# A change to a kernel

A Trainium2 kernel in raw Bass. Each change is traced through the code before it is run; then its result is given, and at the end why.

## The inputs

From the reference program:

~~~python
kernel_name = 'mk_metaformer_d2_conv_nhwc768_r2_d189d4'
~~~

The reference program's inputs, by name, type and shape:

~~~text
x: float32 [1, 32, 32, 384]
L0_conv_qkv_w: float32 [384, 1152]
L0_conv_qkv_b: float32 [1152]
L0_conv_proj_w: float32 [384, 384]
L0_conv_proj_b: float32 [384]
L0_conv_rel_pos_h: float32 [63, 32]
L0_conv_rel_pos_w: float32 [63, 32]
L0_ffn_Wr: float32 [384, 8]
L0_ffn_br: float32 [8]
L0_ffn_Wgu: float32 [8, 384, 768]
L0_ffn_bgu: float32 [8, 768]
L0_ffn_Wd: float32 [8, 384, 384]
L0_ffn_bd: float32 [8, 384]
L1_conv_w_qkv: float32 [640, 384]
L1_conv_w_out: float32 [384, 384]
L1_ffn_Wg_s: float32 [1, 384, 768]
L1_ffn_Wu_s: float32 [1, 384, 768]
L1_ffn_Wd_s: float32 [1, 768, 384]
L1_ffn_Wg_r: float32 [8, 384, 768]
L1_ffn_Wu_r: float32 [8, 384, 768]
L1_ffn_Wd_r: float32 [8, 768, 384]
L1_ffn_W_router: float32 [384, 8]
L1_ffn_expert_bias: float32 [8]
~~~

## The kernel

This version passes the check below. Parts that the changes do not touch are left out, as marked.

~~~python
from contextlib import ExitStack
import concourse.bass as bass
from concourse import mybir
F32 = mybir.dt.float32
F32R = mybir.dt.float32r
I32 = mybir.dt.int32
U32 = mybir.dt.uint32
ACT = mybir.ActivationFunctionType
ALU = mybir.AluOpType
AX = mybir.AxisListType
P = 128
GRID = 32
T = GRID * GRID
NT = T // P
C = 384
KC = C // P
D = 32
G = P // D
QK_SCALE = D ** -0.5
REL_SCALE = D ** 0.5
BANK = 512
HALF = T // BANK
WIN = 7
MASKED = -float(2 ** 100)
E = 8
TOP = 2
ALPHA, LIMIT = 1.702, 7.0
ROUTED_BLOCKS = (TOP * T + E * (P - 1)) // P
REL = 2 * GRID - 1
class Steps:
    def __init__(self, eng, sem):
        self.eng, self.sem, self.n, self.off = eng, sem, 0, None
    def value(self):
        return self.n if self.off is None else self.off + self.n
    def wait(self, ins):
        self.n += 1
        ins.then_inc(self.sem, 1)
        self.eng.wait_ge(self.sem, self.value())
    def enter(self, turn, per_turn):
        self.first, self.per = self.n, per_turn
        self.off = turn * per_turn
    def leave(self, turns):
        assert self.n - self.first == self.per
        self.off = None
        self.n = self.first + self.per * turns
class Moe:
    def __init__(self, layer, inner):
        self.layer, self.I = layer, inner
        self.IC = inner // P
        self.blocks = ROUTED_BLOCKS
        self.blocks_before = layer * ROUTED_BLOCKS
def build(nc, x, qkv_w, qk_b, v_b, proj_w, proj_b, rel_both, Wr0, br0, Wgu0, bgu0, Wd0, bd0,
          w_qkv1, w_out1, Wg_s, Wu_s, Wd_s, Wg_r, Wu_r, Wd_r, Wr1, br1, out):
    ctx = ExitStack()
    base = [nc.sbuf_base + (-nc.sbuf_base) % 64]
    top = [0]
    def sb(name, shape, dt=F32):
        size = 2 if dt == mybir.dt.bfloat16 else 4
        for n in shape[1:]:
            size *= n
        t = nc.alloc_sbuf_tensor_at(name, shape, dt, offset=base[0])
        base[0] += size + (-size) % 64
        top[0] = max(top[0], base[0])
        return t
    moes = [Moe(0, 384), Moe(1, 768)]
    with ctx:
        def sem(name):
            return ctx.enter_context(nc.semaphore(name))
        X = sb("X", [P, NT, C])
        Xn = sb("Xn", [P, NT, C])
        expS = nc.alloc_sbuf_tensor_at("expS", [P, 4, 2 * BANK], F32, offset=base[0] - 4 * NT * C)
# ... lines 72 to 75 left out
        before = sb("before", [P, P])
# ... lines 77 to 117 left out
        V = sb("V", [P, NT, C])
# ... lines 119 to 123 left out
        QKA = sb("QKA", [P, 2, 2, G, T], F32R)
        QA, KA = QKA[:, :, 0], QKA[:, :, 1]
        QKB = sb("QKB", [P, 2, 2, G, T], F32R)
        assert base[0] <= nc.sbuf_usable_end, base[0]
        part = {}
# ... lines 129 to 136 left out
        base[0] = parts_base
# ... lines 138 to 157 left out
        base[0] = shared_base
# ... lines 159 to 164 left out
        PS = ctx.enter_context(nc.psum_tensor("PS", [P, 8, BANK], F32))
        xs = nc.dram_tensor("block_rows_in", [ROUTED_BLOCKS * P, C], F32, kind="Internal").ap()
        ys = nc.dram_tensor("block_rows_out", [ROUTED_BLOCKS * P, C], F32, kind="Internal").ap()
        key_rows = nc.dram_tensor("key_rows", [P, T], F32, kind="Internal").ap()
        zero_rows = nc.dram_tensor("zero_rows", [2 * D, T], F32, kind="Internal").ap()
        mask_rows = nc.dram_tensor("mask_rows", [P, T], F32, kind="Internal").ap()
        part_rows = {name: nc.dram_tensor(f"rows_{name}", [KC, P, T], F32, kind="Internal").ap() for name in part}
# ... lines 172 to 192 left out
        parts_stored = sem("parts_stored")
        a_in = [sem("a_in0"), sem("a_in1")]
        b_in = [sem("b_in0"), sem("b_in1")]
# ... lines 196 to 198 left out
        max_done = sem("max_done")
        nmax_psum = sem("nmax_psum")
        nmax_act = sem("nmax_act")
        score_psum = sem("score_psum")
        exp_done = sem("exp_done")
        pv_done = sem("pv_done")
# ... lines 205 to 242 left out
        A_DMAS = [[16, 7, 6], [18, 3, 2]]
        B_DMAS = [[5, 5, 4], [4, 2, 1]]
        W_LOAD = [16 * 4, 16 * 3]
        W_BEFORE = [0, E * W_LOAD[0]]
        PARTS_STORED = [8, 11]
        def placed(dmas, layer, c):
            return 16 * sum(dmas[la][ch] for la in range(2) for ch in range(KC)
                            if (la, ch) <= (layer, c) and ch % 2 == c % 2)
        HI_JOBS = 16 + KC * HALF
        JOBS = [2 * KC * HALF + 16, (KC + 1) * HALF]
        def jobs(layer):
            q = [("q", c, h) for c in range(KC) for h in range(HALF)]
            k = [("k", c, h) for c in range(KC if layer == 0 else 1) for h in range(HALF)]
            rel = [("relh", n, 0) for n in range(8)] + [("relw", n, 0) for n in range(8)]
            every = q + k[:HALF] + rel + k[HALF:] if layer == 0 else k + q
            assert len(every) == JOBS[layer]
            return every
        def by_act(kind):
            return kind == "q"
        def units(layer):
            out = []
            for half in range(HALF):
                for kt in range(NT):
                    lo, hi = (0, NT - 1) if layer == 0 else (kt - 1, kt + 1)
                    lo, hi = max(lo, 4 * half), min(hi, 4 * half + 3)
                    if lo <= hi:
                        out.append((half, kt, (lo - 4 * half) * P, (hi + 1 - 4 * half) * P))
            return out
        def rel_views(kind, half, a, bank):
            src = PS[:, bank, 0:4 * KC * GRID].rearrange("p (r c n) -> p c r n", r=4, c=KC)
            if kind == "relh":
                return part[f"rh_{half}"][:, :, a * P:(a + 1) * P].rearrange("p c (r n) -> p c r n", r=4), src
            return part[f"rw_{half}"][:, :, :].rearrange("p c (n r) -> p c r n", r=GRID)[:, :, 4 * a:4 * a + 4, :], src
        U = [len(units(0)), len(units(1))]
        PV_BEFORE = [0, KC * U[0]]
        TILES = G * NT
        def keys_of(layer, qt):
            return (0, T) if layer == 0 else (max(qt - 1, 0) * P, min(qt + 2, NT) * P)
        def tiles_at(layer, u):
            return range(TILES * u // U[layer], TILES * (u + 1) // U[layer])
        for layer in range(2):
            assert tiles_at(layer, U[layer] // 2)[0] == TILES // 2
        FIRST, TURNS = 2, (ROUTED_BLOCKS - 2 - 3) // 4
        LAST = FIRST + 4 * TURNS
        def all_blocks(eng, step):
            for b in range(FIRST):
                step(b, b % 4, 4)
            with eng.Fori(0, TURNS) as i:
                for n in range(4):
                    step(i * 4 + (FIRST + n), (FIRST + n) % 4, 4)
            for b in range(LAST, ROUTED_BLOCKS):
                step(b, b % 4, ROUTED_BLOCKS - 1 - b)
        def evacuated(eng, layer, n):
            done = jobs(0) if layer else []
            mine = done + jobs(layer)[:n + 1]
            kind = jobs(layer)[n][0]
            count = sum(by_act(j[0]) == by_act(kind) for j in mine)
            eng.wait_ge(job_act if by_act(kind) else job_dve, count)
        def flat(bank, banks):
            return PS[:, bank:bank + banks, :].rearrange("p b n -> p (b n)")
        @block.sync
        def _(sp):
            x_view = x.rearrange("(t p) c -> p t c", p=P)
            for n in range(4):
                sp.dma_start(X[:, 2 * n:2 * n + 2, :], x_view[:, 2 * n:2 * n + 2, :]).then_inc(x_in[n], 16)
            sp.dma_start(router_w[:, 0], Wr0.rearrange("(k p) e -> p k e", p=P)).then_inc(const_in, 16)
            sp.dma_start(router_w[:, 1], Wr1.rearrange("(k p) e -> p k e", p=P)).then_inc(const_in, 16)
            sp.dma_start(router_b[:, 0], br0.partition_broadcast(P)).then_inc(const_in, 16)
            sp.dma_start(router_b[:, 1], br1.partition_broadcast(P)).then_inc(const_in, 16)
            for layer in range(2):
# ... lines 313 to 327 left out
                if layer == 0:
# ... lines 329 to 333 left out
                    sp.wait_ge(const_stored, 16 * 4)
                parts = part if layer == 0 else part1
                stored = [PARTS_STORED[0] if layer else 0]
                def store(name, lo, hi):
                    sp.dma_start(part_rows[name][lo:hi].rearrange("c p t -> p c t"),
                                 parts[name][:, lo:hi, :].bitcast(F32)).then_inc(parts_stored, 16)
                    stored[0] += 1
                def last_job(kind, a):
                    evacuated(sp, layer, max(n for n, j in enumerate(jobs(layer)) if j[0] == kind and j[1] <= a))
                placing = {}
                def place(dst, src, done):
                    sp.dma_start(dst.bitcast(F32), src).then_inc(done, 16)
                    placing[done.name] = placing.get(done.name, 0) + 1
                def place_heads(dst, name, c, done):
                    order = "(g p) t -> p g t" if name[0] in "qk" else "(p g) t -> p g t"
                    place(dst, part_rows[name][c].rearrange(order, g=G), done)
                def place_direct(dst, name, done):
                    for g in range(G):
                        rows = slice(D * g, D * g + D) if name[0] in "qk" else slice(g, P, G)
                        place(dst[:, g, :], parts[name][rows, 0, :].bitcast(F32), done)
                def place_same(dst, rows, done):
                    place(dst, rows.rearrange("p (a t) -> p a t", a=1).broadcast_to([rows.shape[0], G, T]), done)
                def check(done, dmas):
                    assert placing.pop(done.name) == dmas
# ... lines 358 to 385 left out
                if layer == 0:
# ... lines 387 to 390 left out
                    store("rh_hi", 0, KC)
                    sp.wait_ge(parts_stored, 16 * stored[0])
                    for dst, name in ((QA[0:D, 0], "q_hi"), (QA[3 * D:P, 0], "q_lo"), (QA[D:2 * D, 0], "rh_hi")):
                        place_heads(dst, name, 0, done)
# ... lines 395 to 419 left out
                assert stored[0] == PARTS_STORED[layer]
                sp.wait_ge(a_in[0], placed(A_DMAS, layer, 0))
                sp.wait_ge(parts_stored, 16 * stored[0])
                place_b(0)
                place_a(1)
                sp.wait_ge(v_psum, NT * (layer + 1))
                place_b(1)
                sp.wait_ge(pv_done, PV_BEFORE[layer] + U[layer])
                place_a(2)
                place_b(2)
                m = moes[layer]
                if layer == 0:
                    sp.wait_ge(pv_done, PV_BEFORE[0] + KC * U[0])
                    sp.dma_start(Wqkv[:, :, 0:C + 2 * P], w_qkv1.rearrange("(k p) n -> p k n", p=P)).then_inc(wqkv_in[1], 16)
                def load(b, place):
                    sp.dma_start(xb[:, place, :], xs[bass.ds(b * P, P), :]).then_inc(xb_in[place], 16)
                def step(b, place, more):
                    if more >= 4:
                        sp.wait_ge(bT_psum, b + (m.blocks_before + 1))
                        load(b + 4, place)
                    sp.wait_ge(y_dve, b + (m.blocks_before + 1))
                    sp.dma_start(ys[bass.ds(b * P, P), :], yb[:, place % 2, :]).then_inc(y_stored[place % 2], 16)
                sp.wait_ge(scattered, 16 * TOP * NT * (layer + 1))
                for b in range(4):
# ... lines 444 to 451 left out
        def _(pool):
# ... lines 453 to 461 left out
            for g in range(G):
                rows = slice(D * g, D * g + D)
                st.wait(pool.tensor_scalar(relh_bd[rows, :, g], rel_t[rows, 0, :], REL_SCALE, None, ALU.mult))
                st.wait(pool.tensor_scalar(relw_bd[rows, :, g], rel_t[rows, 1, :], REL_SCALE, None, ALU.mult))
            pool.sem_inc(rel_ready, 1)
            st.wait(pool.memset(ones[:, :], 1.0))
            st.wait(pool.affine_select(out=before[:, :], in_=ones[:, :], compare_op=ALU.is_gt, fill=0.0,
                                       base=0, pattern=[[1, P]], channel_multiplier=-1))
            st.wait(pool.iota(iota_e[:, :], pattern=[[1, E]], base=0, channel_multiplier=0,
                              allow_small_or_imprecise_dtypes=True))
            st.wait(pool.iota(iota_blk[:, :], pattern=[[1, 32]], base=0, channel_multiplier=0,
                              allow_small_or_imprecise_dtypes=True))
            st.wait(pool.iota(thresholds[:, :], pattern=[[P, 8]], base=0, channel_multiplier=0,
                              allow_small_or_imprecise_dtypes=True))
            st.wait(pool.memset(thresholds[:, 0:1], -1.0))
# ... lines 477 to 497 left out
            for layer in range(2):
# ... lines 499 to 503 left out
                m = moes[layer]
                pool.wait_ge(pv_done, PV_BEFORE[layer] + KC * U[layer])
                def load_weights(gate_up, down, dst_gu, dst_d, done):
                    for n, src in enumerate(gate_up):
                        width = 2 * m.I // len(gate_up)
                        pool.dma_start(dst_gu[:, :, n * width:(n + 1) * width],
                                       src.rearrange("(k p) n -> p k n", p=P)).then_inc(done, 16)
                    pool.dma_start(dst_d, down.rearrange("(k p) n -> p k n", p=P)).then_inc(done, 16)
                def expert(e, slot):
                    one = lambda w: w[bass.ds(e, 1)].rearrange("a k n -> (a k) n")
                    gate_up, down = ([Wg_r, Wu_r], Wd_r) if layer else ([Wgu0], Wd0)
                    load_weights([one(w) for w in gate_up], one(down), Wgu[layer][:, slot], Wd[layer][:, slot], w_in)
                    if layer == 0:
                        pool.dma_start(bgu[:, slot, :], bgu0[bass.ds(e, 1)].rearrange("a n -> (a n)").partition_broadcast(P)).then_inc(w_in, 16)
                        pool.dma_start(bd[:, slot, :], bd0[bass.ds(e, 1)].rearrange("a n -> (a n)").partition_broadcast(P)).then_inc(w_in, 16)
                if layer:
                    load_weights([Wg_s, Wu_s], Wd_s, shared_gu[:, :, :], shared_d[:, :, :], shared_in)
# ... lines 521 to 526 left out
                for k in range(TOP):
                    for t in range(NT):
                        pool.indirect_dma_start(
                            xs[:, :], bass.IndirectOffsetOnAxis(ap=row_i[:, k, t:t + 1], axis=0),
                            Xn[:, t, :], None).then_inc(scattered, 16)
                pool.wait_ge(tables_ready, layer + 1)
                with pool.Fori(2, E) as q:
                    done = pool.value_load(end_i[layer][0:1, bass.ds(q, 1)], min_val=1, max_val=m.blocks)
                    pool.wait_ge(w_in, (q * W_LOAD[layer] + W_BEFORE[layer]))
                    pool.wait_ge(y_dve, done + m.blocks_before)
# ... lines 537 to 539 left out
                for t in range(NT):
                    if t >= 4 or layer:
                        pool.wait_ge(added, NT * layer + max(t - 3, 0))
                    for k in range(TOP):
                        pool.indirect_dma_start(
                            got[:, t % 4, k, :], None, ys[:, :],
                            bass.IndirectOffsetOnAxis(ap=row_i[:, k, t:t + 1], axis=0)).then_inc(got_in[t % 4], 16)
        @block.scalar
        def _(act):
            def ln_and_transposes(n):
                def root(half):
                    act.wait_ge(var_ready, 2 * n + half + 1)
                    tiles = slice(NT // 2 * half, NT // 2 * (half + 1))
                    act.activation(std[:, tiles], var_eps[:, tiles], ACT.Sqrt).then_inc(std_ready, 1)
                def copy(half, kc):
                    act.wait_ge(xT_psum, 6 * n + 3 * half + kc + 1)
                    act.activation(XnT[:, kc, half * BANK:(half + 1) * BANK], PS[:, 3 * half + kc, :],
                                   ACT.Copy).then_inc(xT_act, 1)
                root(0)
                if n % 2:
                    root(1)
                for kc in range(KC):
                    copy(0, kc)
                if n % 2 == 0:
                    root(1)
                copy(1, 0)
            for layer in range(2):
                ln_and_transposes(2 * layer)
                act.wait_ge(wqkv_in[layer], 16 * (5 if layer == 0 else 1))
                for n, (kind, a, b) in enumerate(jobs(layer)):
                    act.wait_ge(job_psum, JOBS[0] * layer + n + 1)
                    bank = n % 8
                    cols = slice(b * BANK, (b + 1) * BANK)
                    if kind == "q":
                        if layer == 0:
                            act.activation(q32[:, a, cols], PS[:, bank, :], ACT.Identity, bias=qk_bias[:, a:a + 1]).then_inc(job_act, 1)
                        else:
                            act.activation(q32[:, a, cols], PS[:, bank, :], ACT.Copy).then_inc(job_act, 1)
                        continue
                    if kind == "k":
                        if layer == 0:
                            act.activation(part["k_hi"][:, a, cols], PS[:, bank, :], ACT.Identity,
                                           bias=qk_bias[:, KC + a:KC + a + 1]).then_inc(hi_act, 1)
                        else:
                            act.activation(part["k_hi"][:, a, cols], PS[:, bank, :], ACT.Copy).then_inc(hi_act, 1)
                        continue
                    dst, src = rel_views(kind, "hi", a, bank)
                    act.activation(dst, src, ACT.Copy).then_inc(hi_act, 1)
                base = PV_BEFORE[layer]
                def chunk_exps(c, first):
                    n = c + KC * layer
                    act.wait_ge(nmax_psum, n + 1)
                    for g in range(G):
                        last = act.activation(QKB[3 * D:P, bass.ds(c % 2, 1), 0, g, :].rearrange("p a n -> p (a n)"),
                                              PS[D * g:D * g + D, 4:6, :].rearrange("p b n -> p (b n)"), ACT.Copy)
                    last.then_inc(nmax_act, 1)
                    def unit_exps(unit, par, lo, hi, skip):
                        for pair in range(2):
                            done = c * (2 * U[layer]) + unit * 2 + (2 * base + pair + 1)
                            act.wait_ge(score_psum, done)
                            if pair == 0 and not skip:
                                act.wait_ge(pv_done, c * U[layer] + unit + (base - 1))
                            act.activation(expS[:, 2 * par + pair, :].rearrange("p (b n) -> p b n", b=2)[:, :, lo:hi],
                                           PS[:, 2 * pair:2 * pair + 2, lo:hi], ACT.Exp, scale=QK_SCALE).then_inc(exp_done, 1)
                    if layer == 0:
                        if first:
                            unit_exps(0, 0, 0, BANK, True)
                            unit_exps(1, 1, 0, BANK, True)
                        with act.Fori(1 if first else 0, U[0] // 2) as i:
                            unit_exps(i * 2, 0, 0, BANK, False)
                            unit_exps(i * 2 + 1, 1, 0, BANK, False)
                    else:
                        for unit, (half, kt, lo, hi) in enumerate(units(1)):
                            unit_exps(unit, unit % 2, lo, hi, False)
                act.wait_ge(parts_stored, 16 * PARTS_STORED[layer])
                if layer == 0:
                    chunk_exps(0, True)
                with act.Fori(1 if layer == 0 else 0, KC) as c:
                    chunk_exps(c, False)
                m = moes[layer]
                ln_and_transposes(2 * layer + 1)
                act.wait_ge(gap_ready, layer + 1)
                act.activation(weight[:, 1, :], gap[:, :], ACT.Exp).then_inc(exp_gap, 1)
                o = m.blocks_before
                if layer:
                    for n in range(HALF * m.IC):
                        act.wait_ge(shared_psum, n + 1)
                        if n >= 2:
                            act.wait_ge(shared_hid, n - 1)
                        act.activation(shared_gate[:, n % 2, :], PS[:, 2 * (n % 3), :], ACT.Silu).then_inc(shared_silu, 1)
                def copy_xT(b, par):
                    act.wait_ge(bT_psum, b + (o + 1))
                    if not (isinstance(b, int) and b < 2):
                        act.wait_ge(gu_psum, b + (o - 1))
                    act.activation(xbT[:, par].rearrange("p k n -> p (k n)"), PS[:, 6, 0:C], ACT.Copy).then_inc(bT_act, 1)
                def gate(b, par):
                    if layer:
                        act.wait_ge(gu_psum, b + (o + 1))
                    else:
                        act.wait_ge(pre_dve, b + 1)
                    if not (isinstance(b, int) and b < 2):
                        act.wait_ge(hid_done, b + (o - 1))
                    if layer:
                        act.activation(gated[:, par, 0:m.I], flat(3 * par, 3)[:, 0:m.I], ACT.Silu).then_inc(gate_act, 1)
                    else:
                        act.activation(gated[:, par, 0:m.I], pre[:, par, 0:m.I], ACT.Sigmoid, scale=ALPHA).then_inc(gate_act, 1)
                def copy_hT(b, par):
                    act.wait_ge(hT_psum, b + (o + 1))
                    if not (isinstance(b, int) and b < 2):
                        act.wait_ge(y_psum, b + (o - 1))
                    act.activation(hidT[:, par, 0:3].rearrange("p k n -> p (k n)"),
                                   PS[:, 3 * par, 0:3 * P], ACT.Copy).then_inc(hT_copied, 1)
                def step(b, place, more):
                    par = place % 2
                    copy_hT(b, par)
                    if more >= 2:
                        copy_xT(b + 2, par)
                    if more >= 1:
                        gate(b + 1, 1 - par)
                copy_xT(0, 0)
# ... lines 660 to 663 left out
        def _(dve):
            st = Steps(dve, dve_step)
            def normalise(n, half, eps):
                tiles = range(NT // 2 * half, NT // 2 * (half + 1))
                ts = slice(tiles[0], tiles[-1] + 1)
                for t in tiles:
                    last = dve.bn_aggr(mv[:, t, :], stats[:, t, :])
                st.wait(last)
                dve.tensor_scalar(var_eps[:, ts], mv[:, ts, 1], eps, None, ALU.add).then_inc(var_ready, 1)
                dve.wait_ge(std_ready, 2 * n + half + 1)
                st.wait(dve.reciprocal(rstd[:, ts], std[:, ts]))
                for t in tiles:
                    dve.tensor_scalar(Xn[:, t, :], X[:, t, :], mv[:, t, 0:1], rstd[:, t:t + 1],
                                      ALU.subtract, ALU.mult).then_inc(xn_ready, 1)
            def copy_transposes(n):
                for kc in (1, 2):
                    dve.wait_ge(xT_psum, 6 * n + 3 + kc + 1)
                    dve.tensor_copy(XnT[:, kc, BANK:2 * BANK], PS[:, 3 + kc, :]).then_inc(xT_dve, 1)
            def statistics(t, sem, count):
                dve.wait_ge(sem, count)
                last = dve.bn_stats(stats[:, t, :], X[:, t, :])
                if t % (NT // 2) == NT // 2 - 1:
                    st.wait(last)
            for layer in range(2):
# ... lines 688 to 721 left out
                def values(t, bank):
                    dve.wait_ge(v_psum, t + (NT * layer + 1))
                    width = C if layer == 0 else P
                    dst = V[:, bass.ds(t, 1), 0:width].rearrange("p a n -> p (a n)")
                    if layer == 0:
                        dve.tensor_tensor(dst, PS[:, bank, 0:width], v_bias[:, :], ALU.add).then_inc(v_done, 1)
                    else:
                        dve.tensor_copy(dst, PS[:, bank, 0:width]).then_inc(v_done, 1)
                def maxima(c, part):
                    with dve.Fori(0, TILES // 2 // NT) as i:
                        for qt in range(NT):
                            t = i * NT + (part * TILES // 2 + qt)
                            dve.wait_ge(max_psum, t + (TILES * (KC * layer + c) + 1))
                            lo, hi = keys_of(layer, qt)
                            if c == 0:
# ... lines 737 to 740 left out
                            dve.tensor_reduce(nmax[:, c, bass.ds(t, 1)], src, axis=AX.X if layer and c else AX.XY,
                                              op=ALU.max, negate=True).then_inc(max_done, 1)
                            if c == 0 and qt % G == 0:
                                n = qt // G
# ... lines 745 to 749 left out
                for c in range(KC):
                    for half in range(HALF):
                        if c + 1 < KC:
                            maxima(c + 1, half)
                        dve.wait_ge(pv_done, PV_BEFORE[layer] + U[layer] * c + U[layer] // 2 * (half + 1))
                        if layer or c or half:
                            dve.wait_ge(normalised, HALF * (KC * layer + c) + half)
# ... lines 757 to 787 left out
                dve.wait_ge(exp_gap, layer + 1)
                st.wait(dve.tensor_scalar(weight[:, 0, :], weight[:, 1, :], 1.0, None, ALU.add))
                st.wait(dve.reciprocal(weight[:, 0, :], weight[:, 0, :]))
                st.wait(dve.tensor_tensor(weight[:, 1, :], weight[:, 1, :], weight[:, 0, :], ALU.mult))
                dve.wait_ge(rank_psum, layer + 1)
                rank = PS[:, 7, 0:NT * E].rearrange("p (t e) -> p t e", e=E)
                count = PS[:, 7, NT * E:2 * NT * E].rearrange("p (t e) -> p t e", e=E)
                st.wait(dve.tensor_copy(tile_cum[0][:, :, :], count))
                for r, shift in enumerate((1, 2, 4)):
                    src, dst = tile_cum[r], tile_cum[r + 1]
# ... lines 798 to 806 left out
                st.wait(dve.tensor_tensor(start_row[:, :], blk_cum[3][:, :], blk_cum[0][:, :], ALU.subtract))
                st.wait(dve.tensor_scalar(start_row[:, :], start_row[:, :], float(P), None, ALU.mult))
                st.wait(dve.tensor_tensor(place[:, :, :], tile_cum[3][:, :, :], tile_cum[0][:, :, :], ALU.subtract))
                st.wait(dve.tensor_tensor(place[:, :, :], place[:, :, :], rank, ALU.add))
# ... lines 811 to 820 left out
                st.wait(dve.tensor_reduce(ord_f[:, 0:nr], blk_ge[:, 0:nr], axis=AX.X, op=ALU.add))
                st.wait(dve.tensor_scalar(ord_f[:, 0:nr], ord_f[:, 0:nr], float(E - 1), None, ALU.min))
                dve.tensor_copy(end_i[layer][:, 2:E], blk_cum[3][:, 0:E - 2])
                st.wait(dve.tensor_copy(ord_i[layer][:, 0:nr], ord_f[:, 0:nr]))
# ... lines 825 to 835 left out
                def copy_hT(b, par):
                    dve.wait_ge(hT_psum, b + (o + 1))
                    if not (isinstance(b, int) and b < 2):
                        dve.wait_ge(y_psum, b + (o - 1))
                    dve.tensor_copy(hidT[:, par, 3:6].rearrange("p k n -> p (k n)"),
                                    PS[:, 3 * par + 1, 0:3 * P]).then_inc(hT_copied, 1)
                def hidden(b, par):
                    I = m.I
# ... lines 844 to 854 left out
                    st.wait(dve.tensor_tensor(pre[:, par, 0:2 * I], flat(3 * par, 2)[:, 0:2 * I],
                                              bgu[:, bass.ds(s, 1), :].rearrange("p a n -> p (a n)"), ALU.add))
                    st.wait(dve.tensor_scalar(pre[:, par, 0:I], pre[:, par, 0:I], LIMIT, None, ALU.min))
                    dve.tensor_scalar(pre[:, par, I:2 * I], pre[:, par, I:2 * I], LIMIT, -LIMIT, ALU.min, ALU.max).then_inc(pre_dve, 1)
                    dve.wait_ge(gate_act, b + 1)
# ... lines 860 to 864 left out
                def stored_before(b, par):
                    return b * 8 + (layer * 16 * ((m.blocks + 1 - par) // 2) - 8 * par)
                def copy_y(b, par):
                    if layer == 0:
                        q = dve.value_load(ord_i[layer][0:1, bass.ds(b, 1)], min_val=0, max_val=E - 1)
                    dve.wait_ge(y_psum, b + (o + 1))
                    if layer or not (isinstance(b, int) and b < 2):
                        dve.wait_ge(y_stored[par], stored_before(b, par))
                    if layer:
                        dve.tensor_copy(yb[:, par, :], PS[:, 7, 0:C]).then_inc(y_dve, 1)
                    else:
                        dve.tensor_tensor(yb[:, par, :], PS[:, 7, 0:C],
                                          bd[:, bass.ds(q % 2, 1), :].rearrange("p a n -> p (a n)"), ALU.add).then_inc(y_dve, 1)
                def step(b, place, more):
                    par = place % 2
                    if layer:
                        copy_hT(b, par)
                    if more >= 1:
                        hidden(b + 1, 1 - par)
                    copy_y(b, par)
# ... lines 885 to 909 left out
        def _(pe):
            pe.wait_ge(ident_ready, 1)
            def transposes(n):
                for half in range(HALF):
                    if n % 2:
                        pe.wait_ge(proj_dve, NT * (n // 2) + 3 * (half + 1))
                    for kc in range(KC):
                        for t in range(4 * half, 4 * half + 4):
                            pe.wait_ge(xn_ready, NT * n + t + 1)
                            last = pe.transpose(PS[:, 3 * half + kc, (t % 4) * P:(t % 4 + 1) * P], Xn[:, t, kc * P:(kc + 1) * P], ident[:, :])
                        last.then_inc(xT_psum, 1)
                pe.wait_ge(xT_act, 4 * (n + 1))
                pe.wait_ge(xT_dve, 2 * (n + 1))
            for layer in range(2):
# ... lines 924 to 926 left out
                for n, (kind, a, b) in enumerate(jobs(layer)):
# ... lines 928 to 930 left out
                    if kind in ("q", "k"):
                        col = (0 if kind == "q" else k_col) + a * P
                        for kc in range(KC):
                            last = pe.matmul(PS[:, bank, :], Wqkv[:, kc, col:col + P], XnT[:, kc, b * BANK:(b + 1) * BANK],
                                             start=kc == 0, stop=kc == KC - 1)
                    else:
                        if a == 0 and kind == "relh":
                            evacuated(pe, layer, HALF * KC - 1)
                            pe.wait_ge(rel_ready, 1)
                        table = relh_bd if kind == "relh" else relw_bd
                        for r in range(4):
                            i = 4 * a + r
                            rhs = (q32[:, :, i * GRID:(i + 1) * GRID] if kind == "relh" else
                                   q32[:, :, :].rearrange("p c (h w) -> p c h w", w=GRID)[:, :, :, i])
                            last = pe.matmul(PS[:, bank, r * KC * GRID:(r + 1) * KC * GRID].rearrange("p (c n) -> p c n", c=KC),
                                             table[:, i:i + GRID, :].rearrange("p j g -> p (j g)"), rhs, start=r == 0, stop=r == 3, skip_group_check=True)
                    last.then_inc(job_psum, 1)
                njobs = len(jobs(layer))
                for n in range(njobs - 8, njobs):
                    evacuated(pe, layer, n)
                def values(t):
                    if t >= 2:
                        pe.wait_ge(v_done, NT * layer + t - 1)
                    for kc in range(KC):
                        last = pe.matmul(PS[:, 6 + t % 2, 0:v_width], XnT[:, kc, t * P:(t + 1) * P],
                                         Wqkv[:, kc, v_col:v_col + v_width], start=kc == 0, stop=kc == KC - 1)
                    last.then_inc(v_psum, 1)
                def max_tile(c, t):
                    g, qt = t // NT, t % NT
                    number = TILES * (KC * layer + c) + t
                    lo, hi = keys_of(layer, qt)
                    if c == 0:
                        bank = 2 * (t % 3)
                        if t >= 3:
                            pe.wait_ge(max_done, number - 2)
                    else:
                        bank = 4 if layer == 0 else 4 + qt % 2
                        pe.wait_ge(max_done, number if layer == 0 or t == 0 else number - 1)
                    for k0 in range(lo, hi, BANK):
                        k1 = min(k0 + BANK, hi)
                        last = pe.matmul(PS[:, bank + (k0 - lo) // BANK, 0:k1 - k0], QA[:, c % 2, g, qt * P:(qt + 1) * P],
                                         KA[:, c % 2 if layer == 0 else 0, g, k0:k1], start=True, stop=True)
                    last.then_inc(max_psum, 1)
                def maxima_rows(c):
                    pe.wait_ge(max_done, TILES * (KC * layer + c + 1))
                    for qt in range(NT):
                        for g in range(G):
                            col = NT * g + qt
                            last = pe.matmul(PS[D * g:D * g + D, 4 + qt // 4, (qt % 4) * P:(qt % 4 + 1) * P],
                                             nmax[:, c, col:col + 1].broadcast_to([P, D]), ident[:, :],
                                             start=qt % 4 == 0, stop=qt % 4 == 3, skip_group_check=True)
                    last.then_inc(nmax_psum, 1)
                    pe.wait_ge(nmax_act, KC * layer + c + 1)
                def scores(c, u, pair):
                    half, kt, lo, hi = units(layer)[u]
                    use = 2 * (PV_BEFORE[layer] + U[layer] * c + u) + pair
                    if use >= 2:
                        pe.wait_ge(exp_done, use - 1)
                    for j in range(2):
                        g = 2 * pair + j
                        ks, keys = c % 2 if layer == 0 else 0, slice(kt * P, (kt + 1) * P)
                        queries = slice(half * BANK + lo, half * BANK + hi)
                        pe.matmul(PS[:, 2 * pair + j, lo:hi], KA[:, ks, g, keys], QA[:, c % 2, g, queries],
                                  start=True, stop=False)
                        last = pe.matmul(PS[:, 2 * pair + j, lo:hi], QKB[:, ks, 1, g, keys], QKB[:, c % 2, 0, g, queries],
                                         start=False, stop=True)
                    last.then_inc(score_psum, 1)
                def probabilities(u, g):
                    half, kt, lo, hi = units(layer)[u]
                    return expS[:, 2 * (u % 2) + g // 2, (g % 2) * BANK + lo:(g % 2) * BANK + hi]
                def weighted(c, u):
                    half, kt, lo, hi = units(layer)[u]
                    first, last_one = u % (U[layer] // 2) == 0, (u + 1) % (U[layer] // 2) == 0
                    pe.wait_ge(exp_done, 2 * (PV_BEFORE[layer] + U[layer] * c + u + 1))
                    if first and (layer or c or half):
                        pe.wait_ge(pv_copied, 2 * (2 * (KC * layer + c) + half))
                    for g in range(G):
                        vcol = P * c + D * g if layer == 0 else D * g
                        pe.matmul(PS[D * g:D * g + D, 6, lo:hi], V[:, kt, vcol:vcol + D], probabilities(u, g),
                                  start=first, stop=last_one, skip_group_check=True)
                def sums(c, u):
                    half, kt, lo, hi = units(layer)[u]
                    first, last_one = u % (U[layer] // 2) == 0, (u + 1) % (U[layer] // 2) == 0
                    for g in range(G):
                        last = pe.matmul(PS[D * g:D * g + D, 7, lo:hi], ones[:, 0:D], probabilities(u, g),
                                         start=first, stop=last_one, skip_group_check=True)
                    last.then_inc(pv_done, 1)
                for t in range(TILES):
                    if t % G == 0:
                        values(t // G)
                    if t == 0:
                        pe.wait_ge(a_in[0], placed(A_DMAS, layer, 0))
                    max_tile(0, t)
                pe.wait_ge(pool_const, 2)
                pe.wait_ge(v_done, NT * (layer + 1))
                for c in range(KC):
                    maxima_rows(c)
                    pe.wait_ge(b_in[c % 2], placed(B_DMAS, layer, c))
                    scores(c, 0, 0)
                    scores(c, 0, 1)
                    for u in range(U[layer]):
                        tiles = list(tiles_at(layer, u)) if c + 1 < KC else []
                        if c + 1 < KC and u == 0:
                            pe.wait_ge(a_in[(c + 1) % 2], placed(A_DMAS, layer, c + 1))
                        more = u + 1 < U[layer]
                        if more:
                            scores(c, u + 1, 0)
                        for t in tiles[:1]:
                            max_tile(c + 1, t)
                        if more:
                            scores(c, u + 1, 1)
                        weighted(c, u)
                        for t in tiles[1:2]:
                            max_tile(c + 1, t)
                        sums(c, u)
                        for t in tiles[2:]:
                            max_tile(c + 1, t)
                for t in range(NT):
                    pe.wait_ge(normalised, HALF * (KC * layer + KC - 1) + t // (NT // HALF) + 1)
                    if t == 0 and layer:
                        pe.wait_ge(wqkv_in[1], 32)
                    for kc in range(KC):
                        last = pe.matmul(PS[:, t, 0:C], attT[:, kc, t * P:(t + 1) * P], Wproj[:, kc, :],
                                         start=kc == 0, stop=kc == KC - 1)
                    last.then_inc(proj_psum, 1)
                m = moes[layer]
                transposes(2 * layer + 1)
                pe.wait_ge(const_in, 16 * 4)
                pe.wait_ge(proj_dve, NT * (layer + 1))
                for t in range(NT):
                    for kc in range(KC):
                        last = pe.matmul(PS[:, 6, t * E:(t + 1) * E], XnT[:, kc, t * P:(t + 1) * P], router_w[:, layer, kc, :],
                                         start=kc == 0, stop=kc == KC - 1)
                last.then_inc(route_psum, 1)
                def ranks():
                    pe.wait_ge(picked_ready, layer + 1)
                    pk = picked[:, :, :].rearrange("p t e -> p (t e)")
                    pe.matmul(PS[:, 7, 0:NT * E], before[:, :], pk, start=True, stop=True)
                    pe.matmul(PS[:, 7, NT * E:2 * NT * E], ones[:, :], pk, start=True, stop=True).then_inc(rank_psum, 1)
                o = m.blocks_before
                if layer == 0:
                    ranks()
                else:
                    pe.wait_ge(shared_in, 16 * 3)
                    for n in range(HALF * m.IC):
# ... lines 1076 to 1078 left out
                        for up in range(2):
                            for kc in range(KC):
                                last = pe.matmul(PS[:, 2 * (n % 3) + up, :], shared_gu[:, kc, up * m.I + f * P:up * m.I + (f + 1) * P],
                                                 XnT[:, kc, half * BANK:(half + 1) * BANK], start=kc == 0, stop=kc == KC - 1)
                        last.then_inc(shared_psum, 1)
                        if n == 1:
# ... lines 1085 to 1094 left out
                def transpose_x(b, place):
                    before_layer = layer * ((m.blocks + 3 - place) // 4)
                    pe.wait_ge(xb_in[place], b * 4 + (16 + 16 * before_layer - 4 * place))
                    if not (isinstance(b, int) and b == 0):
                        pe.wait_ge(bT_act, b + o)
                    for kc in range(KC):
                        last = pe.transpose(PS[:, 6, kc * P:(kc + 1) * P], xb[:, place, kc * P:(kc + 1) * P], ident[:, :])
                    last.then_inc(bT_psum, 1)
# ... lines 1103 to 1115 left out
                def transpose_h(b, par):
                    pe.wait_ge(hid_done, b + (o + 1))
                    for i in range(m.IC):
                        last = pe.transpose(PS[:, 3 * par + i // 3, (i % 3) * P:(i % 3 + 1) * P],
                                            hid[:, par, i * P:(i + 1) * P], ident[:, :])
                    last.then_inc(hT_psum, 1)
                def down(b, par):
                    per = 2 if layer else 1
                    q = pe.value_load(ord_i[layer][0:1, bass.ds(b, 1)], min_val=0, max_val=E - 1)
                    pe.wait_ge(hT_copied, b * per + (per + layer * ROUTED_BLOCKS))
                    if not (isinstance(b, int) and b == 0):
                        pe.wait_ge(y_dve, b + o)
                    s = q % 2
                    for i in range(m.IC):
                        last = pe.matmul(PS[:, 7, 0:C], hidT[:, par, i, :], Wd[layer][:, bass.ds(s, 1), i, :],
                                         start=i == 0, stop=i == m.IC - 1)
                    last.then_inc(y_psum, 1)
                def step(b, place, more):
                    par = place % 2
                    if more >= 1:
                        gate_up(b + 1, 1 - par)
                    transpose_h(b, par)
                    if more >= 2:
                        transpose_x(b + 2, (place + 2) % 4)
                    down(b, par)
# ... lines 1141 to 1146 left out
_OUT = ((1, 32, 32, 384), "float32")
def kernel(**inputs):
# ... lines 1149 to 1168 left out
    args = {k: nc.dram_tensor(f"in_{k}", v.shape, mybir.dt.from_np(v.dtype), kind="ExternalInput").ap()
            for k, v in arrays.items()}
    out = nc.dram_tensor("out_0", (T, C), mybir.dt.from_np(np.dtype(_OUT[1])), kind="ExternalOutput").ap()
# ... lines 1172 to 1175 left out
~~~

## The check

Each version is built for the chip and then run in the instruction-level simulator with its race detector on. The run must end, and the outputs must be finite and agree with the reference within bounds. A version can fail by a data race, a semaphore race, a deadlock, NaN or inf, wrong values, a read of memory that it has not written, or a refusal by the build. The simulator fills memory that was never written with NaN and refuses most reads of bytes that still belong to an earlier tile. The race detector takes semaphore waits and drains, with what follows from them, as order. Queue order serves between TensorE's matmuls and transposes, except in the row-tile case below; on another engine it does not order a compute instruction's write after an earlier compute instruction's read, whatever the distance. It also counts as data races, when nothing orders them, two engines on one PSUM bank and 32-partition quadrant, reads included; two matmuls from different row tiles of one tiling mode into one bank and quadrant; and two Pool instructions in which different Q7 cores both read or both write the same 16 partitions, the cores being counted from each operand's start partition. A wait on an engine's compute instruction covers its earlier compute instructions. Most reads of SBUF or PSUM bytes last written under another tensor's name are refused, padding included.

## Change 1, to the kernel above

~~~diff
--- before.py
+++ after.py
@@ -279,9 +279,19 @@
         def keys_of(layer, qt):
             return (0, T) if layer == 0 else (max(qt - 1, 0) * P, min(qt + 2, NT) * P)
         def tiles_at(layer, u):
-            return range(TILES * u // U[layer], TILES * (u + 1) // U[layer])
+            rest = 2 if layer == 0 else 1
+            units_half = U[layer] // 2
+            half, v = u // units_half, u % units_half
+            v -= 0 if half else rest
+            n = units_half - rest
+            if not 0 <= v < n:
+                return range(0)
+            lo, count = TILES // 2 * half, TILES // 2
+            return range(lo + count * v // n, lo + count * (v + 1) // n)
+        def rows_at(layer, u):
+            return {U[layer] // 2: 0, U[layer] - (2 if layer == 0 else 1): 1}.get(u)
         for layer in range(2):
-            assert tiles_at(layer, U[layer] // 2)[0] == TILES // 2
+            assert sorted(t for u in range(U[layer]) for t in tiles_at(layer, u)) == list(range(TILES))
         FIRST, TURNS = 2, (ROUTED_BLOCKS - 2 - 3) // 4
         LAST = FIRST + 4 * TURNS
         def all_blocks(eng, step):
@@ -586,36 +596,38 @@
                     dst, src = rel_views(kind, "hi", a, bank)
                     act.activation(dst, src, ACT.Copy).then_inc(hi_act, 1)
                 base = PV_BEFORE[layer]
-                def chunk_exps(c, first):
-                    n = c + KC * layer
-                    act.wait_ge(nmax_psum, n + 1)
-                    for g in range(G):
-                        last = act.activation(QKB[3 * D:P, bass.ds(c % 2, 1), 0, g, :].rearrange("p a n -> p (a n)"),
+                def copy_rows(c, part):
+                    act.wait_ge(nmax_psum, 2 * (KC * layer + c) + part + 1)
+                    for g in (2 * part, 2 * part + 1):
+                        last = act.activation(QKB[3 * D:P, c % 2, 0, g, :],
                                               PS[D * g:D * g + D, 4:6, :].rearrange("p b n -> p (b n)"), ACT.Copy)
                     last.then_inc(nmax_act, 1)
-                    def unit_exps(unit, par, lo, hi, skip):
-                        for pair in range(2):
-                            done = c * (2 * U[layer]) + unit * 2 + (2 * base + pair + 1)
-                            act.wait_ge(score_psum, done)
-                            if pair == 0 and not skip:
-                                act.wait_ge(pv_done, c * U[layer] + unit + (base - 1))
-                            act.activation(expS[:, 2 * par + pair, :].rearrange("p (b n) -> p b n", b=2)[:, :, lo:hi],
-                                           PS[:, 2 * pair:2 * pair + 2, lo:hi], ACT.Exp, scale=QK_SCALE).then_inc(exp_done, 1)
+                def unit_exps(c, unit, par, lo, hi):
+                    for pair in range(2):
+                        act.wait_ge(score_psum, unit * 2 + (2 * base + c * (2 * U[layer]) + pair + 1))
+                        if pair == 0 and not (layer == 0 and c == 0 and isinstance(unit, int) and unit < 2):
+                            act.wait_ge(pv_done, unit + (c * U[layer] + base - 1))
+                        act.activation(expS[:, 2 * par + pair, :].rearrange("p (b n) -> p b n", b=2)[:, :, lo:hi],
+                                       PS[:, 2 * pair:2 * pair + 2, lo:hi], ACT.Exp, scale=QK_SCALE).then_inc(exp_done, 1)
+                act.wait_ge(parts_stored, 16 * PARTS_STORED[layer])
+                copy_rows(0, 0)
+                copy_rows(0, 1)
+                for c in range(KC):
                     if layer == 0:
-                        if first:
-                            unit_exps(0, 0, 0, BANK, True)
-                            unit_exps(1, 1, 0, BANK, True)
-                        with act.Fori(1 if first else 0, U[0] // 2) as i:
-                            unit_exps(i * 2, 0, 0, BANK, False)
-                            unit_exps(i * 2 + 1, 1, 0, BANK, False)
+                        for first, last_unit in ((0, 2), (8, 10), (14, 16)):
+                            for unit in range(first, last_unit):
+                                unit_exps(c, unit, unit % 2, 0, BANK)
+                                if rows_at(0, unit) is not None and c + 1 < KC:
+                                    copy_rows(c + 1, rows_at(0, unit))
+                            if last_unit < 16:
+                                with act.Fori(0, 3 if first == 0 else 2) as i:
+                                    unit_exps(c, i * 2 + last_unit, 0, 0, BANK)
+                                    unit_exps(c, i * 2 + (last_unit + 1), 1, 0, BANK)
                     else:
                         for unit, (half, kt, lo, hi) in enumerate(units(1)):
-                            unit_exps(unit, unit % 2, lo, hi, False)
-                act.wait_ge(parts_stored, 16 * PARTS_STORED[layer])
-                if layer == 0:
-                    chunk_exps(0, True)
-                with act.Fori(1 if layer == 0 else 0, KC) as c:
-                    chunk_exps(c, False)
+                            unit_exps(c, unit, unit % 2, lo, hi)
+                            if rows_at(1, unit) is not None and c + 1 < KC:
+                                copy_rows(c + 1, rows_at(1, unit))
                 m = moes[layer]
                 ln_and_transposes(2 * layer + 1)
                 act.wait_ge(gap_ready, layer + 1)
@@ -966,24 +978,28 @@
                     else:
                         bank = 4 if layer == 0 else 4 + qt % 2
                         pe.wait_ge(max_done, number if layer == 0 or t == 0 else number - 1)
+                        if t == TILES // 2:
+                            pe.wait_ge(nmax_act, 2 * (KC * layer + c) + 1)
                     for k0 in range(lo, hi, BANK):
                         k1 = min(k0 + BANK, hi)
                         last = pe.matmul(PS[:, bank + (k0 - lo) // BANK, 0:k1 - k0], QA[:, c % 2, g, qt * P:(qt + 1) * P],
                                          KA[:, c % 2 if layer == 0 else 0, g, k0:k1], start=True, stop=True)
                     last.then_inc(max_psum, 1)
-                def maxima_rows(c):
-                    pe.wait_ge(max_done, TILES * (KC * layer + c + 1))
+                def maxima_rows(c, part):
+                    pe.wait_ge(max_done, TILES * (KC * layer + c) + (TILES if c == 0 else TILES // 2 * (part + 1)))
                     for qt in range(NT):
-                        for g in range(G):
+                        for g in (2 * part, 2 * part + 1):
                             col = NT * g + qt
                             last = pe.matmul(PS[D * g:D * g + D, 4 + qt // 4, (qt % 4) * P:(qt % 4 + 1) * P],
                                              nmax[:, c, col:col + 1].broadcast_to([P, D]), ident[:, :],
                                              start=qt % 4 == 0, stop=qt % 4 == 3, skip_group_check=True)
                     last.then_inc(nmax_psum, 1)
-                    pe.wait_ge(nmax_act, KC * layer + c + 1)
                 def scores(c, u, pair):
                     half, kt, lo, hi = units(layer)[u]
                     use = 2 * (PV_BEFORE[layer] + U[layer] * c + u) + pair
+                    if u == 0:
+                        pe.wait_ge(nmax_act, 2 * (KC * layer + c) + pair + 1)
+                        pe.wait_ge(b_in[c % 2], placed(B_DMAS, layer, c))
                     if use >= 2:
                         pe.wait_ge(exp_done, use - 1)
                     for j in range(2):
@@ -1023,22 +1039,24 @@
                     max_tile(0, t)
                 pe.wait_ge(pool_const, 2)
                 pe.wait_ge(v_done, NT * (layer + 1))
+                maxima_rows(0, 0)
+                maxima_rows(0, 1)
+                scores(0, 0, 0)
+                scores(0, 0, 1)
                 for c in range(KC):
-                    maxima_rows(c)
-                    pe.wait_ge(b_in[c % 2], placed(B_DMAS, layer, c))
-                    scores(c, 0, 0)
-                    scores(c, 0, 1)
                     for u in range(U[layer]):
                         tiles = list(tiles_at(layer, u)) if c + 1 < KC else []
-                        if c + 1 < KC and u == 0:
+                        if tiles and tiles[0] == 0:
                             pe.wait_ge(a_in[(c + 1) % 2], placed(A_DMAS, layer, c + 1))
-                        more = u + 1 < U[layer]
-                        if more:
-                            scores(c, u + 1, 0)
+                        if rows_at(layer, u) is not None and c + 1 < KC:
+                            maxima_rows(c + 1, rows_at(layer, u))
+                        after = (c, u + 1) if u + 1 < U[layer] else (c + 1, 0)
+                        if after[0] < KC:
+                            scores(*after, 0)
                         for t in tiles[:1]:
                             max_tile(c + 1, t)
-                        if more:
-                            scores(c, u + 1, 1)
+                        if after[0] < KC:
+                            scores(*after, 1)
                         weighted(c, u)
                         for t in tiles[1:2]:
                             max_tile(c + 1, t)
~~~

### Trace

1. The diff, hunk by hunk.
   - `tiles_at` is respaced, `rows_at` is new, and the assert is replaced.
   - ACT: `chunk_exps` splits into `copy_rows(c, part)` (reads PSUM banks 4-5, writes QKB partitions 96-127, increments `nmax_act`) and `unit_exps(c, unit, ...)`. The chunk loop becomes a Python loop.
   - PE: `max_tile` gains an `nmax_act` wait at t=16. `maxima_rows` takes a part and loses its trailing `nmax_act` wait. `scores` gains `nmax_act` and `b_in` waits at u=0.
   - PE main loop: `maxima_rows` and `scores` of chunk c+1 move into chunk c.

2. Tile spacing. Layer 0 has U=16, so units_half=8, rest=2, n=6. Units 2..7 carry tiles 0..15, units 8..13 carry 16..31, and units 0, 1, 14, 15 carry none. `rows_at` gives {8: 0, 14: 1}.
   In layer 1, half 0 takes kt 0..4 and half 1 takes kt 3..7, so U=10, units_half=5, rest=1, n=4. Units 1..4 carry tiles 0..15, units 5..8 carry 16..31, and `rows_at` gives {5: 0, 9: 1}. Both lists cover 0..31 once, so the new assert holds.

3. ACT loop coverage in layer 0. The segments are units 0-1, Fori 3 giving `i*2 + 2` = 2..7, units 8-9, Fori 2 giving `i*2 + 10` = 10..13, and units 14-15. Every unit appears once in order, with even units on par 0. Units 8 and 14 are literal integers, so `rows_at(0, unit)` is evaluated exactly where PE evaluates it.
   Semaphore values: c=1, unit 10 waits `score_psum` at 20+32+1=53 for pair 0; 52 pairs precede it. Its `pv_done` wait is 10+16-1=25, so units through 8 of chunk 1 are finished and expS slot 0 is free. For layer 1, c=0, unit 0 the wait is 47: all but layer 0's last unit, which uses the other parity. These counts match.

4. Do the `nmax_psum` and `nmax_act` counts agree? Each chunk now makes two increments of each. `copy_rows(c, part)` waits `2 * (KC * layer + c) + part + 1`. `scores` at u=0 waits the same number for its pair. Pair 0 reads g=0,1, which part 0 writes; pair 1 reads g=2,3, which part 1 writes. Increments sit on the last activation or matmul, which covers the earlier ones. The last chunk, KC-1, copies nothing for a later chunk, while the next layer begins with `copy_rows(0, 0)`. The numbering is continuous.

5. Can `maxima_rows(c+1, 0)` overwrite live PSUM in banks 4-5? At layer 0, u=8 it waits `max_done` at 32*(c+1)+16, so DVE has reduced tiles 0..15, all issued by u=7. Earlier ACT reads of banks 4-5 belong to chunk c; `scores(c, 0, 1)` waited their second `nmax_act` earlier on PE. That protects the new write.
   Next, tile 16 writes banks 4 and 5 across all partitions while ACT may still be copying quadrants 0-1. The line `if t == TILES // 2: pe.wait_ge(nmax_act, 2 * (KC * layer + c) + 1)` orders it. Every tile reaching that branch has c≥1.

6. Part 1 follows at u=14 (layer 1: u=9), waiting for all 32 maxima, the last issued at u=13 (u=8). It writes quadrants 2-3. The next write there is chunk c+2's tile 0, which follows `scores(c+1, 0, 1)` and its `nmax_act` wait on PE.
   For chunk 0 both parts are written back to back, and ACT can read quadrants 0-1 while PE writes quadrants 2-3 of the same banks. The Trainium skill's PSUM page states that different quadrants of one bank run clean together, and that a `first_mm` clears bits only on the bank and quadrants written. Each g has its own quadrant, with starts at qt=0 (bank 4) and qt=4 (bank 5), so the accumulation bits hold as well.

7. Does the early QKB write hit a reader? `copy_rows(c+1, ...)` fills buffer (c+1)%2 during chunk c. Its previous reader is `scores` of chunk c-1. ACT has by then waited `score_psum` for chunk c's unit 8 (5 in layer 1), which covers earlier PE work. The initial `parts_stored` wait still precedes every copy, so any overlay with the parts is stored first.
   `place_b` is partly hidden. Whether its rows are disjoint from 96-127 on the query side cannot be seen, but the old copy too was held only by `nmax_psum`, with no `b_in` wait in front; the move adds no printed overlap of a new kind.

8. Can the early `scores(c+1, 0)` read unplaced data or deadlock? At c=0, u=15 it needs `b_in[1]` for chunk 1; SP issues `place_b(1)` after `v_psum`, with no wait on chunk 0's `pv_done`. At c=1 it needs chunk 2, issued after `pv_done` reaches U for chunk 0, already met. `a_in` for c+1 is waited at `tiles[0] == 0`, before its first max tile, hence before these scores.
   In the other direction, `place_a(2)` and `place_b(2)` write buffer 0 once chunk 0's sums are done. The early scores of chunk 1 read buffer 1, apart from the layer-1 key slot 0, whose placement the printed `ks` indexing treats as a single slot. No conflict is printed.

9. The cycle at layer 1, u=9 is the tightest. PE issues `maxima_rows(c+1, 1)`, `scores(c+1, 0, 0)`, then `scores(c+1, 0, 1)` waiting for `copy_rows(c+1, 1)`. ACT does that copy after both exps of unit 9, whose scores were issued at u=8 and whose `pv_done` need is unit 7, also issued. `exp_done` at use-1 for pair 0 needs unit 9 pair 0. ACT proceeds without anything PE issues later, so PE gets released.
   At layer 0, u=8: tile 16 waits for the copy after exps of unit 8, issued at u=7. Also free.

10. DVE order: `maxima(c+1, 0)`, then `pv_done` at half, then the copy, then `maxima(c+1, 1)`. First-half tiles end at u=7 (4), before the half's last sums, and tile 16 precedes `weighted(c, 8)`, whose `pv_copied` needs only the earlier DVE copy. After the chunk, `weighted(c+1, 0)` needs DVE's half-1 copy, which precedes `maxima(c+2, 0)`. There is no circular wait.

11. Exp buffers across chunks: `scores(c+1, 0, pair)` reuses banks 0-3 after `exp_done` at use-1, which is unit U-1 of chunk c, same pair. ACT's unit 0 of chunk c+1 waits `pv_done` through unit U-2. Both U are even, so parity continues and slot 0 is free.

12. Weighing. No fault emerged. Hidden lines could hold another consumer of `nmax_act` whose count was not doubled, but none is printed. The riskiest new access is tile 16's matmul over banks 4-5 while ACT copies part 0, held by the new `nmax_act` wait in `max_tile`; second is the early QKB copy, held by `score_psum`. The forecast is a pass.

Verdict before the run: it passes the check (chance of passing: 88 in 100).

### Result

The version passed the check.

## Why change 1 passed

A near version failed with a data race:

~~~text
PsumBankConflict: PSUM bank conflict (core 0): PE WRITE(PS) and the earlier DVE READ(PS) both use PSUM bank 4, partitions 0-31, and nothing orders them: the earlier instruction is DVE instruction #97 and engine PE is only synchronized with DVE instructions through #96.
Prior Instruction I-2332 : DVE TensorReduce out=[dt.float32@nmax_104_set:R[DVE_tmp_2345][[96, 128], [1, 1]]] in=[dt.float32@PS_set:R[DVE_tmp_2341][[4096, 128], [512, 2], [1, 512]]] op=AluOpType.max axis=AxisListType.XY negate=True  update:S[max_done]++1
[cut]
~~~

From that version to this one:

~~~diff
--- before.py
+++ after.py
@@ -987,5 +987,5 @@
                     last.then_inc(max_psum, 1)
                 def maxima_rows(c, part):
-                    pe.wait_ge(max_done, TILES * (KC * layer + c) + TILES // 2 * (part + 1))
+                    pe.wait_ge(max_done, TILES * (KC * layer + c) + (TILES if c == 0 else TILES // 2 * (part + 1)))
                     for qt in range(NT):
                         for g in (2 * part, 2 * part + 1):
~~~

The likeliest break is at the start of a layer. All 32 tiles of chunk 0 are issued before `maxima_rows(0, 0)`, and `bank = 2 * (t % 3)` cycles them over bank pairs 0-1, 2-3 and 4-5. `maxima_rows` then writes banks 4-5. Part 0 needs the values of only 16 tiles, but later tiles still hold the target banks.

The near version waited for 16 there. PE's strongest printed `max_done` wait was then tile 31's own, `number - 2` = 29 in layer 0, which covers tiles 0 to 28. Tile 29 (29 % 3 = 2) uses banks 4-5, and nothing held its reduce. The message fits: PE is synchronised one DVE instruction short of a TensorReduce over two 512-wide banks, and the conflict is on bank 4, partitions 0-31, the quadrant of g=0. Tile 29 is likely; the message does not number it.

`(TILES if c == 0 else TILES // 2 * (part + 1))` makes part 0 wait for all 32 reduces. For later chunks the half count suffices: tile 16 is issued only after `maxima_rows(c + 1, 0)`, so no reduce beyond the count is outstanding. In the kernel before the change, `TILES * (KC * layer + c + 1)` gave this cover.

The rule, one engine at a time per bank and quadrant with reads included, comes from the check, the message and the Trainium skill's PSUM page.

On a chip. No chip run of this version is shown, and a pass in the simulator leaves that open.

The trace in hindsight. The outcome was right, but the main risk was passed over. Steps 5 and 6 closed the accesses to banks 4-5 for later chunks and against ACT. For chunk 0, step 6 weighed only ACT's copy against PE's write, not DVE's outstanding reduces, and never quoted `TILES if c == 0`. Step 12 therefore ranked tile 16's wait as the riskiest place.

Step 10 is false in "First-half tiles end at u=7 (4), before the half's last sums". In layer 0, u=7 carries tiles 13 to 15, and tile 15 falls in `tiles[2:]`, after `sums`; in layer 1, u=4 carries 12 to 15, and 14 and 15 come after. No cycle results.

Step 7 leaned on the hidden `place_b`, and step 12 left hidden `nmax_act` consumers open. The pass shows no fault from either in this run.

To carry over. When one wait is split into partial counts, check that each part still covers every outstanding reader of the PSUM banks and quadrants it writes, not just the values it consumes, with the first chunk's different bank rotation checked separately.
